# A change to a kernel

A Trainium2 kernel in raw Bass. Each change is traced through the code before it is run; then its result is given, and at the end why.

## The inputs

From the reference program:

~~~python
kernel_name = 'mk_gnn_resnorm_d1_gnn_r8_1e477b'
_drawn_inputs = setup_inputs
def setup_inputs(seed: int=0):
    np.random.seed(seed)
    _w = jnp.asarray
    def _rec_inputs():
        import jax
        import jax.numpy as jnp
        _gk = jax.random.key(seed)
        x = -8.776e-05 + 1 * jax.random.normal(jax.random.fold_in(_gk, 1), (1250, 512), jnp.float32)
        _s = jax.random.randint(jax.random.fold_in(_gk, 2), (10000,), 0, 1250, jnp.int32)
        _d = jax.random.randint(jax.random.fold_in(_gk, 3), (10000,), 0, 1250, jnp.int32)
        _loop = jnp.arange(1250, dtype=jnp.int32)
        src = jnp.concatenate([_s, _d, _loop])
        dst = jnp.concatenate([_d, _s, _loop])
        _o = jnp.argsort(dst, stable=True)
        src = src[_o]
        dst = dst[_o]
        return (x, src, dst)
    x, src, dst = _rec_inputs()
    def _L0_gnn_setup():
        import jax, jax.numpy as jnp
        import numpy as np
        N_NODES = 1250
        IN_F = 512
        OUT_F = 512
        N_EDGES = 20000
        GRID_SIZE = 5
        SPLINE_ORDER = 3
        ALPHA = 0.2
        def _grid():
            step = 2.0 / GRID_SIZE
            return jnp.arange(-SPLINE_ORDER, GRID_SIZE + SPLINE_ORDER + 1, dtype=jnp.float32) * step - 1.0
        def _b_splines(x, grid):
            x = x[..., None]
            bases = ((x >= grid[:-1]) & (x < grid[1:])).astype(x.dtype)
            for p in range(1, SPLINE_ORDER + 1):
                left = (x - grid[:-(p + 1)]) / (grid[p:-1] - grid[:-(p + 1)]) * bases[..., :-1]
                right = (grid[p + 1:] - x) / (grid[p + 1:] - grid[1:-p]) * bases[..., 1:]
                bases = left + right
            return bases
        key = jax.random.key(seed)
        k1, k2, k3, k4, k5, k6 = jax.random.split(key, 6)
        h = jax.random.normal(k1, (N_NODES, IN_F), dtype=jnp.float32)
        edge_index = jax.random.randint(k2, (2, N_EDGES), 0, N_NODES, dtype=jnp.int64)
        xav = float(np.sqrt(2.0 / (IN_F + OUT_F))) * 1.414
        W = jax.random.normal(k3, (IN_F, OUT_F), dtype=jnp.float32) * xav
        a = jax.random.normal(k4, (2 * OUT_F, 1), dtype=jnp.float32) * float(np.sqrt(2.0 / (2 * OUT_F + 1)))
        base_w = jax.random.normal(k5, (OUT_F, IN_F), dtype=jnp.float32) * xav
        n_coef = GRID_SIZE + SPLINE_ORDER
        spline_w = jax.random.normal(k6, (OUT_F, IN_F, n_coef), dtype=jnp.float32) * 0.1
        return {'h': h, 'W': W, 'a': a, 'base_w': base_w, 'spline_w': spline_w, 'edge_index': edge_index}
    _L0_gnn_all = _L0_gnn_setup()
    _L0_gnn_in = {k: v for k, v in _L0_gnn_all.items() if k in ('W', 'a', 'base_w', 'spline_w')}
    del _L0_gnn_all
    return {'x': x, 'src': src, 'dst': dst, 'L0_gnn_W': _L0_gnn_in['W'], 'L0_gnn_a': _L0_gnn_in['a'], 'L0_gnn_base_w': _L0_gnn_in['base_w'], 'L0_gnn_spline_w': _L0_gnn_in['spline_w']}
def setup_inputs(seed=0):
    import zlib
    import numpy as np
    out = dict(_drawn_inputs(seed))
    spreads = {}
    factors = {}
    for name, (base, spread) in spreads.items():
        noise = np.random.default_rng([zlib.crc32(name.encode()), seed]).standard_normal(out[name].shape)
        drawn = base * np.exp(spread * noise) if base else spread * noise
        out[name] = jnp.asarray(drawn.astype(out[name].dtype))
    for name, factor in factors.items():
        out[name] = (out[name] * factor).astype(out[name].dtype)
    return out
~~~

## The kernel

This version passes the check below. Parts that the changes do not touch are left out, as marked.

~~~python
import math
from contextlib import ExitStack
import concourse.bass as bass
from concourse import mybir
N = 1250
F = 512
NC = 168
NBLK = NC // 2
NCP = 176
NT = 10
RP = 1280
LASTP = N - 128 * (NT - 1)
DW = 50
ND = N // DW
CW = DW * NT
LW = 32
LND = RP // LW
MV = LW * NT
TB = 8
NB = NC // TB
# ... lines 21 to 33 stand in the diff
    lo, hi = max(middle(t) - REACH[t // TB], 0), min(middle(t) + REACH[t // TB], ND * CW)
    return [(w, max(lo, CW * w), min(hi, CW * w + CW)) for w in range(lo // CW, (hi - 1) // CW + 1)]
FIRST_TILE = [min(t for t in range(NV) if w in [p[0] for p in stretches(t)]) for w in range(ND)]
LAST_TILE = [max(t for t in range(NV) if w in [p[0] for p in stretches(t)]) for w in range(ND)]
NP = 8
RINGED = (3, 5, 7, 9, 11, 13)
SLOT = 5120
HALF, NEXT, BEGUN = 512, 880, 500
ALU = mybir.AluOpType
ACT = mybir.ActivationFunctionType
AX = mybir.AxisListType
F32 = mybir.dt.float32
F16 = mybir.dt.float16
BF16 = mybir.dt.bfloat16
# ... lines 48 to 59 stand in the diff
        def sb(name, shape, dt=F32):
            return ctx.enter_context(nc.sbuf_tensor(name, shape, dt))
        def sem(name):
            return ctx.enter_context(nc.semaphore(name))
        PS = ctx.enter_context(nc.psum_tensor("PS", [128, 8, 512], F32))
        ident = sb("ident", [128, 128])
        im = sb("im", [128, MV], F16)
# ... lines 67 to 74 stand in the diff
        lplace = sb("lplace", [128, LND, 2])
        r_size = sb("r_size", [1, 5], U16)
        tile_of = sb("tile_of", [128, 2])
        bound = sb("bound", [128, 2, 2])
        bend = sb("bend", [128, 2, 2])
        outside = sb("outside", [128, 3, 2])
# ... lines 81 to 83 left out
        most = sb("most", [8, 1])
        limit = sb("limit", [1, 5, 4])
        turns = sb("turns", [1, 2])
        half = sb("half", [128, 1])
        av = sb("av", [128, 4, 2])
        wa = sb("wa", [128, 4, 2])
        bias = sb("bias", [128, 2 * NP + 2])
        s_part = sb("s_part", [128, NT])
        tmax = sb("tmax", [128, NT])
# ... lines 93 to 95 left out
        den = sb("den", [128, 2, NT])
        den0 = sb("den0", [128, 2])
        st = sb("st", [128, 5, 6])
        mv = sb("mv", [128, 5, 2])
        sd = sb("sd", [128, 5])
        nb = sb("nb", [128, 5])
        eps = sb("eps", [128, 1])
        arena = sb("arena", [128, 39 * SLOT // 4])
        base = nc.sbuf_base - 39 * SLOT
        def at(name, slot, shape, dt=F32, off=0):
            return nc.alloc_sbuf_tensor_at(name, shape, dt, offset=base + slot * SLOT + off)
        xh = at("xh", 0, [128, NT, F], F32R)
        trow = at("trow", 4, [128, RP])
        t_row = nc.dram_tensor("t_row", (2, RP), F32)
# ... lines 110 to 118 stand in the diff
        pl = at("pl", 26, [128, 3, NT, 128], F32R)
        yr = at("yr", 29, [128, 2, F])
        W4 = 4 * F * 2
        R = 23 * SLOT
        scrap = at("scrap", 0, [128, RP], BF16, R + 11 * W4 + 2048)
        ex = at("ex", 33, [128, 3, RP])
        wt = at("wt", 29, [128, 4, F])
        ei = at("ei", 31, [128, 2, NCP], I32)
# ... lines 127 to 133 stand in the diff
        left_key = at("left_key", 36, [128, NCP, 2], F32, 2816)
        NSR, NWS, NWR, NLR = 3, 3, 3, 3
        v_at = (12, 13, 14), (10, 11, 8), (5, 6, 7)
        vset = [[at(f"v{s}{k}", slot, [128, RP]) for k, slot in enumerate(v_at[s])] for s in range(3)]
        s_at = (33, 35), (4, 9), (34, 36)
        sh, sl = ([at(f"s{j}{k}", s_at[k][j], [128, RP], F32R) for k in range(NSR)] for j in range(2))
# ... lines 140 to 144 left out
        wl = [at(f"wl{k}", 0, [128, 2, F], F32R, o) for k, o in enumerate(l_at)]
        xr = at("xr", 17, [128, 5, F])
        s_edge, s_dn, s_w, s_xt, s_xh, s_xr, s_out = (sem(f"s_{n}") for n in (
            "edge", "dn", "w", "xt", "xh", "xr", "out"))
        s_xa = [sem(f"s_xa{i}") for i in range(2)]
        s_wr = [sem(f"s_wr{i}") for i in range(NWR)]
# ... lines 151 to 160 stand in the diff
             "lk", "by_mk", "off", "by", "sq", "neg", "war", "wa", "srow", "trow", "scol", "cnt", "hole", "gentle", "ex", "phi", "ya", "ev", "abs", "q2", "a2",
             "silu", "shi", "root", "fina"))
        (s_rt, s_war_p, s_wa_p, s_sr, s_sc, s_tb, s_ct, s_ovp, s_t, s_agg, s_back, s_unit, s_tile) = (
            sem(f"t_{n}") for n in (
                "rt", "war", "wa", "sr", "sc", "tb", "ct", "ovp", "t", "agg", "back", "unit", "tile"))
        units = [(g, h, q) for g in range(2) for h in range(2) for q in range(NP + 1)]
        NU = len(units)
        HU = NU // 2
        ring = [u for u in range(NU) if u % HU in RINGED]
        kept = [v for v in range(HU) if v not in RINGED]
        spl = [u for u in range(NU) if units[u][2]]
# ... lines 172 to 185 stand in the diff
            return min(TB * b + TB, NV)
        def taken(w):
            return next(k + 1 for k, (v, n) in enumerate(TAKEN) if v <= w < v + n)
        def within(v, lo, hi):
            return nc.s_assert_within(v, lo, hi, skip_runtime_bounds_check_because=CLAMPED)
        def loaded(e, table, lo, hi, least, most):
            _, v = nc.values_load_multi_w_load_instructions(
# ... lines 193 to 235 left out
        def _(e):
# ... lines 237 to 292 left out
        @block.gpsimd
        def _(e):
            e.iota(im[:, :], [[1, MV]], base=-MV // 2, channel_multiplier=0,
                   allow_small_or_imprecise_dtypes=True).then_inc(s_setup, 1)
            e.iota(mid[:, :], [[PER_BATCH, NCP // TB], [PER_TILE, TB]], base=MID, channel_multiplier=0,
# ... lines 298 to 303 stand in the diff
            e.affine_select(out=ident[:, :], in_=ident[:, :], compare_op=ALU.not_equal, fill=1.0, base=0,
                            pattern=[[-1, 128]], channel_multiplier=1).then_inc(s_setup, 1)
            e.memset(xh[:, NT - 1, :].bitcast(F32), 0.0).then_inc(s_setup, 1)
# ... lines 307 to 312 stand in the diff
                   allow_small_or_imprecise_dtypes=True).then_inc(s_setup, 1)
            e.iota(way[:, 1, :], [[1, 2]], base=1, channel_multiplier=2,
                   allow_small_or_imprecise_dtypes=True).then_inc(s_setup, 1)
            for p in range(NP):
                e.memset(bias[:, p:p + 1], 5.5 - (p + 2)).then_inc(s_setup, 1)
            for p in range(NP):
                e.memset(bias[:, NP + p:NP + p + 1], 0.5 ** 0.5 * (5.5 - (p + 2))).then_inc(s_setup, 1)
            e.memset(bias[:, 2 * NP:2 * NP + 1], 2.0 * (1 / 6) ** 0.5).then_inc(s_setup, 1)
            e.iota(lplace[:, :, :], [[MV, LND], [0, 2]], base=MV // 2, channel_multiplier=0,
                   allow_small_or_imprecise_dtypes=True).then_inc(s_setup, 1)
# ... lines 323 to 326 left out
            m.then_inc(s_setup, 1)
            e.wait_ge(s_w, 32)
            e.wait_ge(s_setup, SETUP["rest"])
            e.dma_start(xh[:, 0:NT - 1, :], x[0:1152, :].rearrange("(w p) i -> p w i", p=128)).then_inc(s_xh, 16)
            e.dma_start(xh[0:LASTP, NT - 1, :], x[1152:N, :]).then_inc(s_xh, 16)
            for part, (lo, hi) in enumerate(zip(ADDED, ADDED[1:] + (NT - 1,))):
                e.wait_ge(s_neg, NT if hi == NT - 1 else hi)
                e.dma_start(xl[:, lo:hi, :], x[128 * lo:128 * hi, :].rearrange("(w p) i -> p w i", p=128), accum_op=ALU.add
                            ).then_inc(s_xa[min(part, 1)], 16)
            e.dma_start(xl[0:LASTP, NT - 1, :], x[1152:N, :], accum_op=ALU.add).then_inc(s_xa[1], 16)
            for u in range(NU):
                if u >= NWS:
                    e.wait_ge(*unit_used(u - NWS))
                    e.wait_ge(s_wlo, lows(u - NWS))
                elif u == 0:
                    e.wait_ge(s_agg, 1)
                elif u == 2:
                    e.wait_ge(s_agg, NT)
# ... lines 345 to 368 stand in the diff
            m.then_inc(s_reach, 1)
            e.memset(C[:, :, N:RP], 0).then_inc(s_reach, 1)
            e.memset(top[:, 0:LW], -BIG).then_inc(s_touch, 1)
            t = tile_of[0:NBLK, :]
            e.wait_ge(s_setup, SETUP["tile"])
            e.tensor_scalar(bend[0:NBLK, 0, :], t, -HALFWAY, None, ALU.add).then_inc(s_bound, 1)
            e.tensor_scalar(bound[0:NBLK, 0, :], t, STEP, MID - 0.875, ALU.mult, ALU.add).then_inc(s_bound, 1)
            e.tensor_scalar(bound[0:NBLK, 1, :], t, STEP, MID - 0.875 - NT, ALU.mult, ALU.add).then_inc(s_bound, 1)
            e.wait_ge(s_bound, 1)
            e.scalar_tensor_tensor(out=bend[0:NBLK, 1, :], in0=bend[0:NBLK, 0, :], scalar=(NARROW - WIDE) / HALFWAY ** 2,
                                   in1=bend[0:NBLK, 0, :], op0=ALU.mult, op1=ALU.mult).then_inc(s_bound, 1)
            e.wait_ge(s_bound, 4)
            e.scalar_tensor_tensor(out=bound[0:NBLK, 1, :], in0=bend[0:NBLK, 1, :], scalar=WIDE, in1=bound[0:NBLK, 1, :],
                                   op0=ALU.add, op1=ALU.add).then_inc(s_bound, 1)
            e.tensor_scalar(bend[0:NBLK, 1, :], bend[0:NBLK, 1, :], WIDE, None, ALU.add).then_inc(s_bound, 1)
            e.wait_ge(s_bound, 6)
            e.tensor_tensor(bound[0:NBLK, 0, :], bound[0:NBLK, 0, :], bend[0:NBLK, 1, :], ALU.subtract
                            ).then_inc(s_bound, 1)
            e.wait_ge(s_edge, 16)
            e.tensor_scalar(et[:, 0, :], ei[:, 0, :], 7, None, ALU.arith_shift_right).then_inc(s_bits, 1)
            e.tensor_scalar(et[:, 1, :], ei[:, 0, :], 127, None, ALU.bitwise_and).then_inc(s_bits, 1)
            e.wait_ge(s_bits, 1)
            e.scalar_tensor_tensor(out=left_col[:, :], in0=ei[:, 1, :], scalar=float(NT), in1=et[:, 0, :],
# ... lines 392 to 400 stand in the diff
                e.tensor_reduce(mm[0:NBLK, 1, :], dn[0:NBLK, :, :], AX.X, ALU.max).then_inc(s_tab, 1)
            def left_tiles():
                e.wait_ge(s_tab, 2)
                e.wait_ge(s_bound, 7)
                for v in range(2):
                    e.scalar_tensor_tensor(out=outside[0:NBLK, v, :], in0=mm[0:NBLK, v, :], scalar=float(NT),
                                           in1=bound[0:NBLK, v, :], op0=ALU.mult, op1=(ALU.is_lt, ALU.is_gt)[v]
                                           ).then_inc(s_tab, 1)
                e.tensor_scalar(block_of[0:NBLK, :, :], mm[0:NBLK, :, :], 5, None, ALU.arith_shift_right
                                ).then_inc(s_tab, 1)
            def left_any():
                e.wait_ge(s_tab, 4)
                e.tensor_tensor(outside[0:NBLK, 2, :], outside[0:NBLK, 0, :], outside[0:NBLK, 1, :], ALU.max
                                ).then_inc(s_tab, 1)
            def left_ends():
                f = outside[0:NBLK, 2, :]
                e.wait_ge(s_tab, 6)
                e.wait_ge(s_setup, SETUP["up"])
                e.tensor_tensor(ends[0:NBLK, 0:2, :], way[0:NBLK, :, :], f.unsqueeze(1).broadcast_to([NBLK, 2, 2]),
                                ALU.mult).then_inc(s_tab, 1)
                e.scalar_tensor_tensor(out=ends[0:NBLK, 2, :], in0=block_of[0:NBLK, 0, :], scalar=float(LND), in1=f,
                                       op0=ALU.subtract, op1=ALU.mult, reverse0=True).then_inc(s_tab, 1)
                e.scalar_tensor_tensor(out=ends[0:NBLK, 3, :], in0=block_of[0:NBLK, 1, :], scalar=1.0, in1=f,
                                       op0=ALU.add, op1=ALU.mult).then_inc(s_tab, 1)
            def most_of_tiles():
                e.wait_ge(s_rt, 1)
                e.tensor_reduce(most[:, :], PS[0:8, 7, 128:128 + NBLK], AX.X, ALU.max).then_inc(s_tab, 1)
            def most_of_halves():
                e.wait_ge(s_rt, 2)
                e.tensor_reduce(limit[:, 0, :], PS[0:1, 7, 256:264].rearrange("p (k j) -> p k j", j=2), AX.X, ALU.max
                                ).then_inc(s_tab, 1)
            def left_none():
                e.wait_ge(s_tab, 11)
                e.wait_ge(s_setup, SETUP["limits"])
                e.tensor_tensor(limit[:, 4, :], limit[:, 0, :], limit[:, 1, :], ALU.mult).then_inc(s_tab, 1)
                e.tensor_scalar(turns[:, 0:1], limit[:, 0, 0:1], 0.0, None, ALU.is_equal).then_inc(s_tab, 1)
            def left_limits():
                e.wait_ge(s_tab, 12)
                e.tensor_tensor(limit[:, 4, :], limit[:, 4, :], limit[:, 2, :], ALU.add).then_inc(s_tab, 1)
                e.wait_ge(s_tab, 14)
                e.scalar_tensor_tensor(out=limit[:, 4, :], in0=limit[:, 3, :], scalar=turns[:, 0:1], in1=limit[:, 4, :],
                                       op0=ALU.mult, op1=ALU.add).then_inc(s_tab, 1)
            first_tile, first_block, after_block = (limit[:, 4, k:k + 1] for k in (0, 2, 3))
            def left_numbers():
                e.wait_ge(s_tab, 15)
                ends_of = limit[:, 4, :].rearrange("p (k j) -> p k j", j=2)
                sizes = r_size[:, 0:4].rearrange("p (k j) -> p k j", j=2)
                e.tensor_copy(sizes[:, :, 0], ends_of[:, :, 0]).then_inc(s_tab, 1)
                e.tensor_tensor(sizes[:, :, 1], ends_of[:, :, 1], ends_of[:, :, 0], ALU.subtract).then_inc(s_tab, 1)
                e.tensor_tensor(turns[:, 1:2], after_block, first_block, ALU.subtract).then_inc(s_tab, 1)
            def left_table():
                e.wait_ge(s_tab, 18)
                e.scalar_tensor_tensor(out=r_size[:, 4:5], in0=limit[:, 4, 1:2], scalar=first_tile, in1=turns[:, 1:2],
                                       op0=ALU.subtract, op1=ALU.mult).then_inc(s_tab, 1)
            def left_inside():
                e.wait_ge(s_sq, 1)
                e.wait_ge(s_reach, 2)
                e.tensor_tensor(left_in[:, :], left_sq[:, :], reach_col[:, :], ALU.is_lt).then_inc(s_left, 1)
            def left_keys():
                e.wait_ge(s_left, 1)
# ... lines 461 to 496 stand in the diff
                            (0, NC), (1, NC + 1), (0, LND - 1), (1, LND), (1, LND * NC))))
            def greatest_of(j, d, k):
                return e.tensor_tensor_reduce(out=scrap[:, d], in0=trow[:, d], in1=Z[:, j, d], scale=1.0,
                                              scalar=-BIG, op0=ALU.subtract, op1=ALU.max, accum_out=top[:, k:k + 1])
            def marks(w0, w1, j0=0, j1=NT):
# ... lines 502 to 511 left out
            e.wait_ge(s_left, 2)
            with e.Fori(0, tiles) as j:
# ... lines 514 to 517 left out
                with e.Fori(within(n0, 0, LND * NC), within(n1, 1, LND * NC)) as n:
                    w = within(n + start, 0, LND - 1)
                    d = bass.ds(w * LW, LW)
                    e.tensor_tensor(kk[:, :, :], left_key[:, bass.ds(tile, 1), :], lplace[:, bass.ds(w, 1), :],
                                    ALU.subtract).then_inc(s_ovk, 1)
# ... lines 523 to 570 left out
            def small(j):
# ... lines 572 to 584 left out
            def weigh(j, p=0):
                lo, hi = pieces(j)[p]
# ... lines 587 to 692 left out
            def scale(w):
# ... lines 694 to 718 left out
            for u in range(4, NU + 1):
# ... lines 720 to 731 left out
                if 5 < w <= 10:
                    scale(w - 6)
            for w in range(5, NT):
                residual(w)
                moments(w)
                scale(w)
        @block.scalar
# ... lines 739 to 774 stand in the diff
                e.mul(strow[0:98, 1, :], PS[0:98, 6, 0:384], SLOPE).then_inc(s_srow, 1)
            def evacuate_counts(w, n):
                ps = PS[:, w % 6:w % 6 + n, 0:CW].rearrange("p w (b a) -> p a w b", a=NT)
                c, z = (t[:, :, DW * w:DW * (w + n)].rearrange("p a (w b) -> p a w b", w=n) for t in (C, Z))
                e.wait_ge(s_ct, LAST_TILE[w + n - 1] + 1)
                e.copy(c, ps).then_inc(s_cnt, 1)
                if w >= MARKED:
                    return
                if w == 0:
                    e.wait_ge(s_setup, SETUP["bigb"])
                e.activation(z, ps, ACT.Relu, bias=bias[:, 2 * NP + 1:2 * NP + 2], scale=-BIG).then_inc(s_hole, 1)
            def minus_x(k):
# ... lines 787 to 817 stand in the diff
                              PS[:, 6 + k % 2, lo // 64:hi // 64].rearrange("p (j a) -> p j a", a=2)[:, :, 0], SLOPE - 1
                              ).then_inc(s_scol, 1)
            for k in range(len(NEGATIVE_AT), NT):
                minus_x(k)
            def grow(j, p=0):
                lo, hi = pieces(j)[p]
                b = ex[:, j % 3, lo:hi]
                if (j, p) != (0, 0):
                    e.wait_ge(s_z, upto(j, p) - 1)
                e.wait_ge(s_small, smalls(j + 1))
                e.activation(b, b, ACT.Exp, bias=sm[:, 1, j:j + 1]).then_inc(s_ex, 1)
# ... lines 829 to 835 left out
            def normalise(j):
                e.wait_ge(s_agg, j + 1)
                e.wait_ge(s_rden, j + 1)
                if j >= 2:
                    e.wait_ge(s_back, j - 1)
                e.mul(yr[:, j % 2, :], PS[:, 5 + j % 2, :], den[:, 1, j:j + 1]).then_inc(s_ya, 1)
            def evacuate(j):
                e.wait_ge(s_back, j + 1)
                e.copy(xt[:, :, 128 * j:128 * j + 128], PS[:, 7, :].rearrange("p (f r) -> p f r", f=4)).then_inc(s_ev, 1)
# ... lines 845 to 881 left out
            def scale(w):
# ... lines 883 to 932 left out
        def _(e):
# ... lines 934 to 942 left out
            def w_times_a(c):
                if c == 0:
                    e.wait_ge(s_w, 32)
                    e.matmul(PS[:, 6, 0:128], nought[:, 0:128], nought[:, 0:128], start=True, stop=True)
                for k in range(4):
                    m = e.matmul(PS[32 * k:32 * k + 2, 6, 0:128], av[:, c, :], wt[:, c, 128 * k:128 * k + 128],
                                 start=(c == 0), stop=(c == 3))
                if c == 3:
                    m.then_inc(s_war_p, 1)
# ... lines 952 to 960 left out
            def st_rows(it):
                if it == 0:
                    e.wait_ge(s_wa, 1)
                    e.wait_ge(s_xt, 16)
                    e.wait_ge(s_setup, SETUP["xpad"])
                    e.matmul(PS[:, 6, 0:384], nought[:, 0:128], nought[:, 0:384], start=True, stop=True)
                for k, (lo, hi) in enumerate(TCH):
                    m = e.matmul(PS[32 * k:32 * k + 2, 6, 0:hi - lo], wa[:, it, :], xt0[:, it, lo:hi], start=(it == 0),
                                 stop=(it == 3))
                if it == 3:
                    m.then_inc(s_sr, 1)
            def s_column():
                e.wait_ge(s_srow, 2)
                e.wait_ge(s_tab, 11)
# ... lines 975 to 981 left out
                    m.then_inc(s_sc, 1)
            def cleared(w):
                e.matmul(PS[:, w % 6, 0:CW], nought[:, 0:128], nought[:, 0:CW], start=True, stop=False)
            def keep_warm(n):
                for k in range(n):
                    e.matmul(PS[:, 6, 0:CW], nought[:, 0:128], nought[:, 0:CW], start=True, stop=True)
# ... lines 988 to 1023 stand in the diff
                    left = loaded(e, r_size, 4, 5, 1, LND * NC)[0]
            e.wait_ge(s_scol, 4)
            with e.Fori(0, left) as n:
                e.wait_ge(s_ovm, n + 1)
                e.nop(nofuse=True)
                e.matmul(PS[:, 7, 0:MV], one_still[:, 0, :], one_moving[:, 0, :], start=True, stop=True
                         ).then_inc(s_ovp, 1)
            def turn(j, p=0):
                a, b = blocks(j, p)
                e.wait_ge(s_p, upto(j, p))
                if b == NT:
                    e.wait_ge(s_setup, SETUP["wpad"])
                if j >= 2:
                    e.wait_ge(s_plo, upto(j - 2, len(pieces(j - 2)) - 1))
                for k in range(a, b):
                    if j and k == 8:
                        e.wait_ge(s_plo, upto(j - 1, len(pieces(j - 1)) - 1))
# ... lines 1041 to 1094 left out
            def product(u, ic, tl):
# ... lines 1096 to 1098 left out
                first = h == 0 and q == 0 and ic == 0
# ... lines 1100 to 1106 left out
                hi, lo = whole_parts(sh, u), whole_parts(sl, u)
# ... lines 1108 to 1162 left out
~~~

## The check

Each version is built for the chip and then run in the instruction-level simulator with its race detector on. The run must end, and the outputs must be finite and agree with the reference within bounds. A version can fail by a data race, a semaphore race, a deadlock, NaN or inf, wrong values, a read of memory that it has not written, or a refusal by the build. The simulator fills memory that was never written with NaN and refuses most reads of bytes that still belong to an earlier tile.

## Change 1, to the kernel above

~~~diff
--- before.py
+++ after.py
@@ -21,13 +21,31 @@
 NV = NC - 1
 NOWHERE = 1255
 RB = 4
-BY_SCALAR, BY_TOO = 3, 12
+BY_SCALAR = 5
+SINGLE = (0, BY_SCALAR, NB - 3, NB - 2, NB - 1)
+LANES = 8
 MID, PER_TILE, PER_BATCH = 45, 75, 602
 WIDE, NARROW = 158.0, 90.0
 STEP, HALFWAY = 75.25, (NC - 1) / 2
 def reach(t):
     return WIDE - (WIDE - NARROW) * ((t - HALFWAY) / HALFWAY) ** 2
-REACH = [2 * math.ceil(max(reach(t) + 1 for t in range(TB * b, TB * b + TB)) / 2) for b in range(NB)]
+def groups():
+    found, b = [], 0
+    while b < NB:
+        n = 1 if b in SINGLE or b + 1 in SINGLE else 2
+        found.append((b, n))
+        b += n
+    return found
+GROUPS = groups()
+IN_LANES = [b not in (0, BY_SCALAR) for b, _ in GROUPS]
+NG = len(GROUPS)
+GROUP_OF = [g for g, (_, n) in enumerate(GROUPS) for _ in range(n)]
+def reach_of(g):
+    b, n = GROUPS[g]
+    most = max(reach(t) + 1 for t in range(TB * b, TB * (b + n)))
+    step = LANES if IN_LANES[g] else 2
+    return step * math.ceil(most / step)
+REACH = [reach_of(g) for g in GROUP_OF]
 def middle(t):
     return MID + PER_BATCH * (t // TB) + PER_TILE * (t % TB)
 def stretches(t):
@@ -48,12 +66,13 @@
 F32R = mybir.dt.float32r
 I32 = mybir.dt.int32
 U16 = mybir.dt.uint16
+F8 = mybir.dt.float8e4
 BIG = 1.0e30
 SLOPE = 0.2
 EPS = 1e-5
 CLAMPED = "the table of ranges is clamped on the chip before it is loaded"
 SETUP = {n: k + 1 for k, n in enumerate(
-    ["im", "mid", "tile", "nought", "id0", "ident", "rest", "xpad", "bigb", "wpad", "half", "eps", "down", "up"]
+    ["im", "mid", "tile", "im8", "lane", "nought", "id0", "ident", "rest", "xpad", "bigb", "wpad", "half", "eps", "down", "up"]
     + [f"bias{p}" for p in range(2 * NP + 1)] + ["lplace", "limits"])}
 def build(nc, x, xT, edges, dstN, WT, a2, baseT, splT, out):
     with ExitStack() as ctx:
@@ -67,8 +86,10 @@
         one_still = sb("one_still", [128, 1, 128], BF16)
         one_moving = sb("one_moving", [128, 1, MV], BF16)
         mk = sb("mk", [128, NCP, 2], F16)
-        mk_by = sb("mk_by", [128, 2, TB])
+        mk_by = sb("mk_by", [128, TB])
         off = sb("off", [128, TB // 2, 2 * REACH[BY_SCALAR]], F16)
+        im8 = sb("im8", [128, MV // LANES], F16)
+        lane = sb("lane", [128, LANES], F16)
         lk = sb("lk", [128, NCP, 2], F16)
         kk = sb("kk", [128, 1, 2], F16)
         mm = sb("mm", [128, 2, 2], I32)
@@ -110,9 +131,11 @@
         C = at("C", 5, [128, NT, RP], U16)
         Z = at("Z", 10, [128, NT, RP], BF16)
         xt0 = at("xt0", 19, [128, 4, RP])
-        oh = at("oh", 23, [128, RB, TB, MV], BF16)
-        still = at("still", 27, [128, RB, TB, 128], BF16)
-        nought = at("nought", 28, [128, HALF], BF16, 3072)
+        oh = [at(f"oh{k}", 23 + k, [128, TB, MV], BF16) for k in range(RB)]
+        oh8 = [at(f"oh8{k}", 23 + k, [128, 2 * TB, MV], F8) for k in range(RB)]
+        word = [at(f"word{k}", 23 + k, [128, 2 * TB, MV // 4], I32) for k in range(RB)]
+        still = [at(f"still{k}", slot, [128, 2 * TB, 128], BF16) for k, slot in enumerate((27, 28, 37, 38))]
+        nought = at("nought", 28, [128, HALF], BF16, 4096)
         xl = at("xl", 15, [128, NT, F], F32R)
         xt = at("xt", 19, [128, 4, RP])
         ph = at("ph", 23, [128, 3, NT, 128], F32R)
@@ -127,7 +150,14 @@
         et = at("et", 31, [128, 2, NCP], I32, 1408)
         mid = at("mid", 31, [128, NCP], F32, 2816)
         dn = at("dn", 33, [128, 2, 128], I32)
-        off_too = [at(f"off{k}", 34 + k, [128, TB // 2, 2 * REACH[BY_TOO]], F16) for k in range(2)]
+        hit = [at(f"hit{k}", 34 + k, [128, 2 * TB, MV // LANES], F16) for k in range(2)]
+        pat8 = at("pat8", 34, [128, NCP, LANES], F8, 1280)
+        pat = at("pat", 34, [128, NCP, LANES // 4], I32, 1280)
+        gk = at("gk", 35, [128, NCP, 2], F16, 1280)
+        mi = at("mi", 31, [128, NCP], I32, 3520)
+        ln = at("ln", 31, [128, NCP], I32, 4224)
+        gi = at("gi", 34, [128, NCP], I32, 2688)
+        lp = at("lp", 35, [128, NCP, 2], F16, 1984)
         war = at("war", 33, [128, 128], F32, 2048)
         strow = at("strow", 32, [128, 2, 384])
         left_col, left_sq, left_in, reach_col = (at(f"left{k}", 36, [128, NCP], F32, 704 * k) for k in range(4))
@@ -151,10 +181,12 @@
         s_wh = [sem(f"s_wh{i}") for i in range(NWS)]
         s_tline = sem("s_tline")
         s_setup = sem("s_setup")
-        (s_reach, s_bits, s_col, s_mk, s_bound, s_left, s_tab, s_mv, s_head, s_ovk, s_ovm, s_ovs, s_ova, s_ovz, s_marked, s_early, s_near, s_touch, s_first, s_next, s_begun, s_late, s_tmax, s_small, s_z, s_p, s_den, s_rden, s_plo,
+        s_gk = sem("s_gk")
+        s_pat = sem("s_pat")
+        (s_reach, s_bits, s_col, s_mk, s_bound, s_left, s_tab, s_mi, s_ln, s_hit, s_mv, s_head, s_ovk, s_ovm, s_ovs, s_ova, s_ovz, s_marked, s_early, s_near, s_touch, s_first, s_next, s_begun, s_late, s_tmax, s_small, s_z, s_p, s_den, s_rden, s_plo,
          s_a3, s_b3, s_spl, s_slo, s_wlo, s_res, s_bns, s_bna, s_rstd, s_nb, s_fin) = (
             sem(f"v_{n}") for n in (
-                "reach", "bits", "col", "mk", "bound", "left", "tab", "mv", "head", "ovk", "ovm", "ovs", "ova", "ovz", "marked", "early", "near", "touch", "first", "next", "begun", "late", "tmax", "small", "z", "p", "den", "rden", "plo",
+                "reach", "bits", "col", "mk", "bound", "left", "tab", "mi", "ln", "hit", "mv", "head", "ovk", "ovm", "ovs", "ova", "ovz", "marked", "early", "near", "touch", "first", "next", "begun", "late", "tmax", "small", "z", "p", "den", "rden", "plo",
                 "a3", "b3", "spl", "slo", "wlo", "res", "bns", "bna", "rstd", "nb", "fin"))
         (s_lk, s_by_mk, s_off, s_by, s_sq, s_neg, s_war, s_wa, s_srow, s_trow, s_scol, s_cnt, s_hole, s_gentle, s_ex, s_phi, s_ya, s_ev, s_abs, s_q2, s_a2,
          s_silu, s_shi, s_root, s_fina) = (sem(f"a_{n}") for n in (
@@ -172,14 +204,11 @@
         sq6, sq2 = (1 / 6) ** 0.5, 0.5 ** 0.5
         GR = (5 * 128, N - 5 * 128)
         TCH = ((0, 384), (384, 768), (768, 1024), (1024, RP))
-        WA_AT, WT_AT, ST_AT, SC_AT = (0, 1, 2, 3), 5, (7, 8, 9, 10), 12
-        ENDS_AT, MOST_AT, SIZES_AT = 6, 8, NB - 1
-        NEGATIVE_AT = {8 + k: k for k in range(NT - 3)}
-        DIFFERENCES_AT, ONES_AT = (4, 5, 6, 7), (8, 9)
+        LOADS_AT = NB - 3
+        NEGATIVE_AT = {10 + k: k for k in range(NT - 1)}
         ADDED = (0, 4, NT - 3)
         TAKEN = [(w, 2) for w in range(0, 22, 2)] + [(22, 1), (23, 1), (24, 1)]
         MARKED, NEAR = 20, 2
-        LOADS_AT = SIZES_AT - 2
         WARM_AT = range(11, NB - 2)
         TABLE = 19
         def done(b):
@@ -298,6 +327,10 @@
                    allow_small_or_imprecise_dtypes=True).then_inc(s_setup, 1)
             e.iota(tile_of[:, :], [[1, 2]], base=0, channel_multiplier=2,
                    allow_small_or_imprecise_dtypes=True).then_inc(s_setup, 1)
+            e.iota(im8[:, :], [[LANES, MV // LANES]], base=-MV // 2, channel_multiplier=0,
+                   allow_small_or_imprecise_dtypes=True).then_inc(s_setup, 1)
+            e.iota(lane[:, :], [[1, LANES]], base=0, channel_multiplier=0,
+                   allow_small_or_imprecise_dtypes=True).then_inc(s_setup, 1)
             e.memset(nought[:, :], 0.0).then_inc(s_setup, 1)
             e.memset(ident[:, :], 0.0).then_inc(s_setup, 1)
             e.wait_ge(s_setup, SETUP["id0"])
@@ -307,6 +340,10 @@
             e.memset(xt0[:, :, N:RP], 0.0).then_inc(s_setup, 1)
             e.memset(bias[:, 2 * NP + 1:2 * NP + 2], BIG).then_inc(s_setup, 1)
             e.memset(ex[:, 0:3, N:RP], 0.0).then_inc(s_setup, 1)
+            e.wait_ge(s_ln, 1)
+            e.tensor_copy(gk[:, :, :], gi[:, :].unsqueeze(2).broadcast_to([128, NCP, 2])).then_inc(s_gk, 1)
+            e.wait_ge(s_ln, 2)
+            e.tensor_copy(lp[:, :, :], ln[:, :].unsqueeze(2).broadcast_to([128, NCP, 2])).then_inc(s_gk, 1)
             e.memset(half[:, :], 0.5).then_inc(s_setup, 1)
             e.memset(eps[:, :], EPS).then_inc(s_setup, 1)
             e.iota(way[:, 0, :], [[-1, 2]], base=NC, channel_multiplier=-2,
@@ -345,24 +382,54 @@
                 e.dma_start(wh[u % NWS][:, :, :], w_source(u)).then_inc(s_wh[u % NWS], 16)
         @block.vector
         def _(e):
-            def moving(b):
-                if b >= RB:
-                    e.wait_ge(s_ct, done(b - RB))
-                if b in (BY_SCALAR, BY_TOO):
-                    return
-                h = REACH[b]
+            def moving():
+                h = REACH[0]
+                e.wait_ge(s_mk, 1)
                 e.tensor_tensor(
-                    oh[:, b % RB, :, 0:2 * h].rearrange("p k (m b) -> p k m b", b=2),
+                    oh[0][:, :, 0:2 * h].rearrange("p k (m b) -> p k m b", b=2),
                     im[:, MV // 2 - h:MV // 2 + h].rearrange("p (m b) -> p m b", b=2).unsqueeze(1)
                     .broadcast_to([128, TB, h, 2]),
-                    mk[:, TB * b:TB * b + TB, :].unsqueeze(2).broadcast_to([128, TB, h, 2]),
-                    ALU.is_equal).then_inc(s_mv, 1)
+                    mk[:, 0:TB, :].unsqueeze(2).broadcast_to([128, TB, h, 2]), ALU.is_equal).then_inc(s_mv, 1)
+            def hits(g):
+                b, n = GROUPS[g]
+                k, m = TB * n, REACH[b] // LANES
+                if g == 1:
+                    e.wait_ge(s_gk, 1)
+                    e.wait_ge(s_setup, SETUP["im8"])
+                e.tensor_tensor(
+                    hit[g % 2][:, 0:k, 0:2 * m].rearrange("p k (m b) -> p k m b", b=2),
+                    im8[:, MV // 2 // LANES - m:MV // 2 // LANES + m].rearrange("p (m b) -> p m b", b=2).unsqueeze(1)
+                    .broadcast_to([128, k, m, 2]),
+                    gk[:, TB * b:TB * b + k, :].unsqueeze(2).broadcast_to([128, k, m, 2]), ALU.is_equal).then_inc(s_hit, 1)
+            def lane_table():
+                e.wait_ge(s_gk, 2)
+                e.wait_ge(s_setup, SETUP["lane"])
+                e.tensor_tensor(pat8[:, :, :].rearrange("p k (m b) -> p k m b", b=2),
+                                lane[:, :].rearrange("p (m b) -> p m b", b=2).unsqueeze(1)
+                                .broadcast_to([128, NCP, LANES // 2, 2]),
+                                lp[:, :, :].unsqueeze(2).broadcast_to([128, NCP, LANES // 2, 2]), ALU.is_equal,
+                                saturate=False
+                                ).then_inc(s_pat, 1)
+            def lanes(g):
+                b, n = GROUPS[g]
+                k, m, q = TB * n, 2 * REACH[b] // LANES, LANES // 4
+                if g == 1:
+                    e.wait_ge(s_pat, 1)
+                e.wait_ge(s_hit, sum(IN_LANES[0:g + 1]))
+                e.tensor_tensor(
+                    word[g % RB][:, 0:k, 0:q * m].rearrange("p k (m b) -> p k m b", b=q),
+                    hit[g % 2][:, 0:k, 0:m].unsqueeze(3).broadcast_to([128, k, m, q]),
+                    pat[:, TB * b:TB * b + k, :].unsqueeze(2).broadcast_to([128, k, m, q]), ALU.mult).then_inc(s_mv, 1)
             def places_of(k):
                 return im[:, MV // 2:MV // 2 + 128].rearrange("p (m b) -> p m b", b=2).unsqueeze(1).broadcast_to(
                     [128, k, 64, 2])
-            def one_hot_still(b):
-                e.tensor_tensor(still[:, b % RB, :, :].rearrange("p k (m b) -> p k m b", b=2), places_of(TB),
-                                lk[:, TB * b:TB * b + TB, :].unsqueeze(2).broadcast_to([128, TB, 64, 2]), ALU.is_equal
+            def one_hot_still(g):
+                b, n = GROUPS[g]
+                k = TB * n
+                if g >= RB:
+                    e.wait_ge(s_ct, done(sum(GROUPS[g - RB]) - 1))
+                e.tensor_tensor(still[g % RB][:, 0:k, :].rearrange("p k (m b) -> p k m b", b=2), places_of(k),
+                                lk[:, TB * b:TB * b + k, :].unsqueeze(2).broadcast_to([128, k, 64, 2]), ALU.is_equal
                                 ).then_inc(s_head, 1)
             for b in range(NCP // TB):
                 m = e.memset(reach_col[:, TB * b:TB * b + TB], float(REACH[b] ** 2) if b < NB else 0.0)
@@ -392,9 +459,10 @@
                                    op0=ALU.mult, op1=ALU.add).then_inc(s_col, 1)
             e.wait_ge(s_setup, SETUP["mid"])
             e.wait_ge(s_col, 1)
-            e.tensor_tensor(mk[:, :, :], left_col[:, :].unsqueeze(2).broadcast_to([128, NCP, 2]),
-                            mid[:, :].unsqueeze(2).broadcast_to([128, NCP, 2]), ALU.subtract).then_inc(s_mk, 1)
-            e.wait_ge(s_mk, 1)
+            e.tensor_tensor(mi[:, :], left_col[:, :], mid[:, :], ALU.subtract).then_inc(s_mi, 1)
+            e.wait_ge(s_mi, 1)
+            e.tensor_scalar(gi[:, :], mi[:, :], -LANES, None, ALU.bitwise_and).then_inc(s_ln, 1)
+            e.tensor_scalar(ln[:, :], mi[:, :], LANES - 1, None, ALU.bitwise_and).then_inc(s_ln, 1)
             def least_and_most():
                 e.wait_ge(s_dn, 16)
                 e.tensor_reduce(mm[0:NBLK, 0, :], dn[0:NBLK, :, :], AX.X, ALU.min).then_inc(s_tab, 1)
@@ -461,36 +529,43 @@
                 e.scalar_tensor_tensor(out=left_key[:, :, :], in0=left_in[:, :].unsqueeze(2).broadcast_to([128, NCP, 2]),
                                        scalar=30000.0, in1=left_col[:, :].unsqueeze(2).broadcast_to([128, NCP, 2]),
                                        op0=ALU.mult, op1=ALU.add).then_inc(s_left, 1)
-            for b in range(NB):
-                moving(b)
-                if b == 0:
-                    e.wait_ge(s_lk, 1)
-                one_hot_still(b)
-                if b == 1:
+            e.wait_ge(s_lk, 1)
+            e.wait_ge(s_setup, SETUP["im"])
+            one_hot_still(0)
+            moving()
+            for g in range(1, NG):
+                if IN_LANES[g]:
+                    hits(g)
+                if g == 3:
+                    left_any()
+                if g == 4:
+                    left_inside()
+                if g == 6:
+                    most_of_tiles()
+                if g == 8:
+                    most_of_halves()
+                if g == 9:
+                    left_numbers()
+                if g == 1:
+                    lane_table()
+                one_hot_still(g)
+                if g == 2:
+                    left_tiles()
+                if g == 3:
+                    left_ends()
+                if g == 4:
+                    left_keys()
+                if g == 8:
+                    left_none()
+                if g == 9:
+                    left_table()
+                if IN_LANES[g]:
+                    lanes(g)
+                if g == 1:
                     least_and_most()
-                if b == 2:
-                    left_tiles()
-                if b == 3:
-                    left_any()
-                if b == 4:
-                    left_ends()
-                if b == 6:
-                    left_inside()
-                if b == 7:
-                    left_keys()
-                if b == ENDS_AT + 2:
-                    most_of_tiles()
-                if b == MOST_AT + 4:
-                    most_of_halves()
-                if b == MOST_AT + 5:
-                    left_none()
-                if b == MOST_AT + 6:
+                if g == 8:
                     left_limits()
-                if b == MOST_AT + 7:
-                    left_numbers()
-                if b == MOST_AT + 8:
-                    left_table()
-                if b == LOADS_AT:
+                if GROUPS[g][0] == LOADS_AT:
                     e.wait_ge(s_tab, TABLE)
                     first, tiles, first_win, many, left = (
                         within(v, *ends) for v, ends in zip(loaded(e, r_size, 0, 5, 0, LND * NC), (
@@ -739,36 +814,26 @@
         def _(e):
             e.wait_ge(s_bits, 2)
             e.copy(lk[:, :, :], et[:, 1, :].unsqueeze(2).broadcast_to([128, NCP, 2])).then_inc(s_lk, 1)
+            e.wait_ge(s_mi, 1)
+            e.copy(mk[:, :, :], mi[:, :].unsqueeze(2).broadcast_to([128, NCP, 2])).then_inc(s_mk, 1)
             def moving_by_scalar():
                 h, b = REACH[BY_SCALAR], BY_SCALAR
                 k = TB // 2
                 e.wait_ge(s_setup, SETUP["im"])
                 e.wait_ge(s_mk, 1)
-                apart = TB * (BY_TOO - b)
-                e.copy(mk_by[:, :, :], mk[:, TB * b:TB * b + 2 * apart, 0].rearrange("p (a k) -> p a k", a=2)[:, :, 0:TB]
-                       ).then_inc(s_by_mk, 1)
+                e.copy(mk_by[:, :], mk[:, TB * b:TB * b + TB, 0]).then_inc(s_by_mk, 1)
                 e.wait_ge(s_by_mk, 1)
                 for part in range(2):
                     if part:
                         e.wait_ge(s_by, part)
                     for t in range(k):
                         m = e.activation(off[:, t, :], im[:, MV // 2 - h:MV // 2 + h], ACT.Abs,
-                                         bias=mk_by[:, 0, part * k + t:part * k + t + 1], scale=-1.0)
+                                         bias=mk_by[:, part * k + t:part * k + t + 1], scale=-1.0)
                     m.then_inc(s_off, 1)
                     e.wait_ge(s_off, part + 1)
-                    e.activation(oh[:, b % RB, part * k:part * k + k, 0:2 * h], off[:, :, :], ACT.Relu, bias=1.0,
+                    e.activation(oh[GROUP_OF[b] % RB][:, part * k:part * k + k, 0:2 * h], off[:, :, :], ACT.Relu, bias=1.0,
                                  scale=-1.0).then_inc(s_by, 1)
             moving_by_scalar()
-            def differences(t):
-                h = REACH[BY_TOO]
-                return e.activation(off_too[t // 4][:, t % 4, :], im[:, MV // 2 - h:MV // 2 + h], ACT.Abs,
-                                    bias=mk_by[:, 1, t:t + 1], scale=-1.0).then_inc(s_off, 1)
-            def ones_of(part):
-                h, k = REACH[BY_TOO], TB // 2
-                e.wait_ge(s_ct, done(BY_TOO - RB))
-                e.wait_ge(s_off, 2 + k * part + k)
-                e.activation(oh[:, BY_TOO % RB, part * k:part * k + k, 0:2 * h], off_too[part][:, :, :], ACT.Relu, bias=1.0,
-                             scale=-1.0).then_inc(s_by, 1)
             def st_rows():
                 e.wait_ge(s_sr, 1)
                 e.copy(strow[0:98, 0, :], PS[0:98, 6, 0:384]).then_inc(s_srow, 1)
@@ -787,31 +852,25 @@
                 e.wait_ge(s_xh, 32)
                 e.mul(xl[:, k, :], xh[:, k, :].bitcast(F32), -1.0).then_inc(s_neg, 1)
             for b in range(NB):
+                if b == 3:
+                    e.wait_ge(s_war_p, 1)
+                    e.copy(war[0:98, :], PS[0:98, 6, 0:128]).then_inc(s_war, 1)
+                if b == 5:
+                    e.wait_ge(s_wa_p, 4)
+                    e.copy(wa[:, :, :].rearrange("p (a b) c -> p a b c", b=2),
+                           PS[:, 6:8, 0:4].rearrange("p b (a c) -> p a b c", c=2)).then_inc(s_wa, 1)
+                if b == 10:
+                    st_rows()
                 for w, n in TAKEN:
                     if LAST_TILE[w + n - 1] // TB == b:
                         evacuate_counts(w, n)
-                if b == WA_AT[-1]:
-                    e.wait_ge(s_war_p, 1)
-                    e.copy(war[0:98, :], PS[0:98, 6, 0:128]).then_inc(s_war, 1)
-                if b == WT_AT:
-                    e.wait_ge(s_wa_p, 4)
-                    e.copy(wa[:, :, :].rearrange("p (a b) c -> p a b c", b=2),
-                           PS[:, 6:8, 0:4].rearrange("p b (a c) -> p a b c", c=2)).then_inc(s_wa, 1)
                 if b == 2:
                     e.wait_ge(s_setup, SETUP["half"])
-                    e.wait_ge(s_mk, 1)
                     e.activation(left_sq[:, :], mk[:, :, 0], ACT.Square, bias=half[:, :]).then_inc(s_sq, 1)
-                if b in DIFFERENCES_AT:
-                    differences(2 * DIFFERENCES_AT.index(b))
-                    differences(2 * DIFFERENCES_AT.index(b) + 1)
-                if b in ONES_AT:
-                    ones_of(ONES_AT.index(b))
-                if b == ST_AT[-1]:
-                    st_rows()
                 if b in NEGATIVE_AT:
                     k = NEGATIVE_AT[b]
                     minus_x(k)
-                if b == SC_AT:
+                if b == 15:
                     e.wait_ge(s_sc, 4)
                     for k, (lo, hi) in enumerate(TCH):
                         e.mul(s_part[:, lo // 128:hi // 128],
@@ -988,36 +1047,37 @@
             e.wait_ge(s_setup, SETUP["nought"])
             for w in range(6):
                 cleared(w)
-            for b in range(NB):
+            for g, (b, n) in enumerate(GROUPS):
                 if b == BY_SCALAR:
                     e.wait_ge(s_by, 2)
-                elif b == BY_TOO:
-                    e.wait_ge(s_by, 4)
                 else:
-                    e.wait_ge(s_mv, b + 1 - (b > BY_SCALAR) - (b > BY_TOO))
-                e.wait_ge(s_head, b + 1)
-                for t in range(TB * b, done(b)):
-                    o = middle(t) - REACH[b]
+                    e.wait_ge(s_mv, g + 1 - (b > BY_SCALAR))
+                e.wait_ge(s_head, g + 1)
+                moved = (oh8 if IN_LANES[g] else oh)[g % RB]
+                for t in range(TB * b, done(b + n - 1)):
+                    k, o = t - TB * b, middle(t) - REACH[b]
                     for w, lo, hi in stretches(t):
                         if w >= 6 and t == FIRST_TILE[w]:
                             e.wait_ge(s_hole, taken(w - 6))
                             cleared(w)
-                        m = e.matmul(PS[:, w % 6, lo - CW * w:hi - CW * w], still[:, b % RB, t % TB, :],
-                                     oh[:, b % RB, t % TB, lo - o:hi - o], start=False, stop=(t == LAST_TILE[w]))
+                        m = e.matmul(PS[:, w % 6, lo - CW * w:hi - CW * w], still[g % RB][:, k, :],
+                                     moved[:, k, lo - o:hi - o], start=False, stop=(t == LAST_TILE[w]))
                     m.then_inc(s_ct, 1)
                 if b in WARM_AT:
                     e.matmul(PS[:, w % 6, 0:CW], nought[:, 0:128], nought[:, 0:CW], start=False, stop=False)
-                if b in WA_AT:
-                    w_times_a(WA_AT.index(b))
-                if b == WT_AT:
+                if g in (1, 2):
+                    w_times_a(2 * g - 2)
+                    w_times_a(2 * g - 1)
+                if g == 3:
                     wa_column()
-                if b == ENDS_AT:
+                if g == 4:
                     ends_along()
-                if b == MOST_AT:
+                if g in (4, 5):
+                    st_rows(2 * g - 8)
+                    st_rows(2 * g - 7)
+                if g == 6:
                     most_along()
-                if b in ST_AT:
-                    st_rows(ST_AT.index(b))
-                if b == SC_AT:
+                if g == 8:
                     s_column()
                 if b == LOADS_AT:
                     e.wait_ge(s_tab, TABLE)
~~~

### Trace

1. The hunks in order.
- Constants: `BY_SCALAR` = 5, `BY_TOO` gone, `GROUPS`, `IN_LANES`, `REACH` rounded to 8 in lane groups.
- `F8`; `SETUP` gains `im8`, `lane`.
- `mk_by` becomes [128, 8]; new `im8` [128, 40], `lane` [128, 8].
- `oh`, `oh8`, `word` alias slots 23 to 26; `still` takes slots 27, 28, 37, 38; `nought` moves to slot 28 + 4096.
- `off_too` gone; new `hit`, `pat8`/`pat`, `gk`, `mi`, `ln`, `gi`, `lp` in slots 31, 34, 35.
- New `s_gk`, `s_pat`, `s_mi`, `s_ln`, `s_hit`.
- `LOADS_AT` = 18, `NEGATIVE_AT` = batches 10 to 18.
- GpSimd: two iotas, two copies (`gk`, `lp`).
- Vector: `moving`, `hits`, `lane_table`, `lanes`, `one_hot_still(g)`; `mi`, `gi`, `ln`; loop over groups.
- Scalar: writes `mk`; `differences`, `ones_of` gone; PSUM copies moved.
- Tensor: loop over groups, helpers moved.

2. Groups. NB = 21, SINGLE = (0, 5, 18, 19, 20). GROUPS: g0 (0,1), g1 (1,2), g2 (3,1), g3 (4,1), g4 (5,1), g5 (6,2), g6 (8,2), g7 (10,2), g8 (12,2), g9 (14,2), g10 (16,1), g11 (17,1), g12 (18,1), g13 (19,1), g14 (20,1). Lanes everywhere but g0 and g4. Largest reach: 158 + 1 rounds to 160, so 2h = 320 = MV, `hit` needs 40 columns and `word` 80; both fit.

3. `SETUP`. The two iotas follow `tile_of` and precede `nought`, in list order. The two copies increment `s_gk`, so the later counts stand.

4. Bytes. `oh8`: 16 × 320 = 5120, one slot. `still1` is slot 28, 0 to 4096; `nought` 4096 to 5120. Slot 31: `ei` 0 to 1408, `et` to 2816, `mid` to 3520, `mi` to 4224, `ln` to 4928. Slot 34: `hit0` 0 to 1280, `pat` to 2688, `gi` to 3392. Slot 35: `hit1` 0 to 1280, `gk` to 1984, `lp` to 2688. `still3` ends slot 38 at 4096, inside the 39 slots. Apart from the tensors that alias on purpose (`pat8`/`pat`, `oh8`/`word`), the new tensors are disjoint among themselves. Earlier users of slots 37 and 38 would be in lines 140 to 144, which are left out.

5. Do the new tensors meet `ex`? `ex = at("ex", 33, [128, 3, RP])`: a row is 1280 × 4 = 5120 bytes, so rows are slots 33, 34, 35. `e.memset(ex[:, 0:3, N:RP], 0.0)` touches bytes 5000 to 5120 of each, past 3392 and 2688. No overlap with the pad. Later writes to `ex`, apart from the one in `grow`, are in omitted lines.

6. Deadlock on GpSimd's new waits? `e.wait_ge(s_ln, 1)` stands after `wpad`. Vector reaches `s_ln` needing `SETUP["tile"]`, `SETUP["mid"]`, `s_edge`, all issued before that point. `half`, `up`, `limits` now come later, and their waiters run after `s_ln`. The chain has no cycle here.

7. `SETUP` waits and ordering. `e.wait_ge(s_setup, SETUP["im8"])` is met at count 4, `SETUP["lane"]` at 5. GpSimd issues its iotas back to back with one increment each, the form used for `im` and `mid`; each wait names the count of its own producer.

8. Arithmetic. `mi` = column − middle as int32. `gi` = `mi & -8`, `ln` = `mi & 7`, exact in two's complement. `im8` runs −160 to 152 by 8; the slice 20 − m to 20 + m starts at −8m = −REACH, matching `o = middle(t) - REACH[b]`. `pat8` holds fp8 1.0 = 0x38 in one byte of eight; a word is 0, 0x38, 0x3800, 0x380000 or 0x38000000 = 56 × 2^24. Each has three significant bits, so the fp32 ALU multiply by 0 or 1 returns it exactly. fp16 `gk` is exact below 2048 and multiples of 8 stay exact to 16384; the largest column of a real edge is 12 499. The values agree with the old one-hot.

9. Operands. Access patterns have three free dims each. `pat` is read as int32 after `pat8` is written as fp8 on the same bytes, ordered by `e.wait_ge(s_pat, 1)`; `word` is written and `oh8` read, ordered by `s_mv`. These are different names over one address; the bytes are written before the read. The matmul pairs a bf16 stationary with an fp8 moving operand. The Trainium skill does not say whether mixed types are accepted, nor whether `tensor_tensor` takes `saturate=False` or mixes fp16 and int32 inputs. These remain open risks of refusal.

10. `s_mv`, `s_hit`, `s_head`. `s_mv`: g0 gives 1, g1 to g3 give 2 to 4, g5 gives 5. Tensor waits `g + 1 - (b > BY_SCALAR)`: g3 waits 4, g5 waits 5, g14 waits 14. `s_hit` for g5 is `sum(IN_LANES[0:6])` = 4, its own. `s_head` is g + 1.

11. Ring reuse. `one_hot_still(g)` waits `s_ct >= done(sum(GROUPS[g-4]) - 1)`: g4 waits 8, g5 waits done(2) = 24, g14 waits done(16) = 136. `lanes(g)` follows it, so `word[g % 4]` is covered too, including g8 over the scalar's `oh[0]` through done(5) = 48.

12. `hit` reuse. `hits(3)` writes `hit[1]`, last read by `lanes(1)` on the same engine. Between: `hits(2)`, then `lanes(2)` behind `e.wait_ge(s_hit, 2)`. That wait observes completion of `hits(2)`, issued after `lanes(1)` on a strict FIFO queue, so the write comes after it.

13. The scalar's buffer. `GROUP_OF[5]` = 4, and 4 % RB = 0, so the Relu writes `oh[0][:, part*4:part*4+4, 0:2h]`. Before, batch 3 used slot 3, first use of that slot. `oh[0]` is now also written by vector `moving()` and read by g0's matmuls, tiles 0 to 7. What holds the scalar back? `moving_by_scalar` waits `SETUP["im"]`, `s_mk`, `s_by_mk`, `s_off`, `s_by`: all its own or setup. The only `s_ct` wait on this path stood in the removed `ones_of`. The wait on `s_ct >= 8` in `one_hot_still(4)` binds vector only. Both `moving()` and the scalar start from `s_mk` = 1. REACH[0]: reach(7) ≈ 100.9, so 102, 204 columns; REACH[5]: reach(47) ≈ 145.0, about 146 to 148. Columns 0 to 204 of rows 0 to 7 overlap. The scalar's write is unordered against vector's write and against tensor's reads on every schedule, and one batch's data overwrites the other's.

14. Remaining places. PSUM bank 6: `w_times_a` (g1, g2), `s_war_p` at scalar b = 3, `wa_column` g3, `s_wa` at b = 5 before `st_rows(0)` at g4; scalar's earlier evacuations need only tiles before that. `wa_column`, `ends_along`, `most_along` bodies are left out. `s_tab` order: 2, 5, 6, 9, 10, 11, 13, 15, 18, 19, as before. `minus_x` covers k = 0 to 8, then 9. `left_sq` reads `mk` after the scalar's own `s_mk` wait.

15. Weighing. A build refusal over mixed dtypes or `saturate` would come first but rests on nothing printed. The conflict on `oh[0]` in step 13 is certain from the printed lines and occurs at the start of the run, before any output is compared. The forecast is a data race between the scalar's Relu into `oh[0]` and group 0's write and reads.

Verdict before the run: it fails with a data race (chance of passing: 4 in 100).

### Result

The version read memory that it had not written, or went out of bounds.

~~~text
RuntimeError: Attempt to read data for sbuf tensor pat_86 (id: 84) accessed memory that's potentially conflicting with
  - pat8_85 (line 127, 
~~~

## Trying a fix

The message refuses a read through `pat_86` (id 84) of bytes held by `pat8_85`; "line 127" belongs to `pat8_85`, and the list is cut there. Both start in slot 34 at offset 1280 and span 176 × 8 = 1408 bytes. `lane_table` writes them as `pat8`, then `lanes(1)` reads them as `pat`. The wait on `s_pat` orders the accesses but does not hand the bytes to the second tensor. The line `pat = at("pat", ...)` set this off. The same slip follows in `word`, written by `lanes` and read as `oh8` by the matmuls. A repair must keep writer and reader in one allocation and change only the type of the access, since int32 multiplication by word is the change's purpose. Casting the `pat8` and `oh8` views inside `lanes` mends both.

~~~diff
--- before.py
+++ after.py
@@ -134,5 +134,4 @@
         oh = [at(f"oh{k}", 23 + k, [128, TB, MV], BF16) for k in range(RB)]
         oh8 = [at(f"oh8{k}", 23 + k, [128, 2 * TB, MV], F8) for k in range(RB)]
-        word = [at(f"word{k}", 23 + k, [128, 2 * TB, MV // 4], I32) for k in range(RB)]
         still = [at(f"still{k}", slot, [128, 2 * TB, 128], BF16) for k, slot in enumerate((27, 28, 37, 38))]
         nought = at("nought", 28, [128, HALF], BF16, 4096)
@@ -153,5 +152,4 @@
         hit = [at(f"hit{k}", 34 + k, [128, 2 * TB, MV // LANES], F16) for k in range(2)]
         pat8 = at("pat8", 34, [128, NCP, LANES], F8, 1280)
-        pat = at("pat", 34, [128, NCP, LANES // 4], I32, 1280)
         gk = at("gk", 35, [128, NCP, 2], F16, 1280)
         mi = at("mi", 31, [128, NCP], I32, 3520)
@@ -418,7 +416,8 @@
                 e.wait_ge(s_hit, sum(IN_LANES[0:g + 1]))
                 e.tensor_tensor(
-                    word[g % RB][:, 0:k, 0:q * m].rearrange("p k (m b) -> p k m b", b=q),
+                    oh8[g % RB][:, 0:k, 0:4 * q * m].bitcast(I32).rearrange("p k (m b) -> p k m b", b=q),
                     hit[g % 2][:, 0:k, 0:m].unsqueeze(3).broadcast_to([128, k, m, q]),
-                    pat[:, TB * b:TB * b + k, :].unsqueeze(2).broadcast_to([128, k, m, q]), ALU.mult).then_inc(s_mv, 1)
+                    pat8[:, TB * b:TB * b + k, :].bitcast(I32).unsqueeze(2).broadcast_to([128, k, m, q]),
+                    ALU.mult).then_inc(s_mv, 1)
             def places_of(k):
                 return im[:, MV // 2:MV // 2 + 128].rearrange("p (m b) -> p m b", b=2).unsqueeze(1).broadcast_to(
~~~

Each table is now written and read under one name. Rows of 8 and 320 bytes and the slice starts are multiples of 4, so the int32 views have whole words. No byte or count moves. The race of step 13 does not arise: `groups()` pairs batches 3 and 4, so batch 5 is group 3 and first uses `oh[3]`. The main risk is that `bitcast`, printed only between 4-byte types, refuses a change of width; fp8 matmul operands come next. Chance of passing: 80 in 100.

The patched version passed the check.

The pass confirms that tables written and read under one name, viewed by a width-changing `bitcast`, satisfy the check, even though `oh` and `oh8` still share slots 23 to 26; the patched version was not run on a chip. The patch only quiets the check: the bytes, operations and waits stay the same, and nothing of the change is given up. No run tested the `oh8` hunk alone, so the refusal predicted for `word` is not proven.

## Why change 1 failed

The rule comes from the message and the stated check: the simulator refuses most reads through one tensor of bytes last written through another. Before the change, the printed `oh` was written and read under one name, so no read of it met the rule.

By the code, the read is ordered and its start is 4-byte aligned, so only the checker objects to this access.

The trace in hindsight. Step 9 reached the place and closed it wrongly: "These are different names over one address; the bytes are written before the read." It took ordering by `s_pat` to suffice.

Steps 13 and 15 were false in calling the `oh[0]` conflict certain "on every schedule". The patched version leaves `oh[GROUP_OF[b] % RB]` and its waits unchanged, and it passed with the race detector on. The error began in step 2, which listed the groups wrongly. At b = 3 neither 3 nor 4 is in `SINGLE`, so `n` is 2, and the same holds at b = 16. The 13 groups are (0,1), (1,2), (3,2), (5,1), (6,2), (8,2), (10,2), (12,2), (14,2), (16,2), (18,1), (19,1), (20,1), in lanes everywhere but g0 and g3. So `GROUP_OF[5]` is 3 and the Relu writes `oh[3]`, the first use of that ring buffer, which needs no `s_ct` wait.

Steps 10 to 12 carry the same miscount: g3 waits on `s_by` and has no `hits(3)`, there is no g14, and it is g7, not g8, that reuses the scalar's buffer, behind done(5) = 48.

Step 9's refusal risks, mixed dtypes and `saturate=False`, did not occur: the build accepted them.

To carry over. When a change places a second tensor over the same SBUF bytes, for instance to reinterpret them as another dtype, check that the name being read is the one through which those bytes were last written; the simulator refuses most reads otherwise, whatever semaphore orders them, while a `.bitcast` view of the written tensor passed here.
